# A change to a kernel

A Trainium2 kernel in Tile. Each change is traced through the code before it is run; then its result is given, and at the end why.

## The inputs

The reference program's inputs, by name, type and shape:

~~~text
x: float32 [4, 512, 512]
ctx_2048: float32 [4, 512, 512]
g_xattn: float32 [2]
g_ffn: float32 [2]
L0_xattn_w: float32 [512]
L0_xattn_u: float32 [512]
L0_ffn_w1: float32 [2048, 512]
L0_ffn_w2: float32 [2048, 512]
L0_ffn_w3: float32 [512, 2048]
L1_xattn_wq: float32 [512, 512]
L1_xattn_bq: float32 [512]
L1_xattn_wkv: float32 [1024, 512]
L1_xattn_bkv: float32 [1024]
L1_xattn_wp: float32 [512, 512]
L1_xattn_bp: float32 [512]
L1_ffn_gamma: float32 [512]
L1_ffn_W: float32 [512, 512]
~~~

## The kernel

This version passes the check below. Parts that the changes do not touch are left out, as marked.

~~~python
import math
from itertools import groupby
from contextlib import ExitStack
import concourse.bass as bass
import concourse.tile as tile
from concourse import mybir
from concourse.masks import make_identity
from concourse._compat import with_exitstack
F32 = mybir.dt.float32
F32R = mybir.dt.float32r
BF16 = mybir.dt.bfloat16
I8 = mybir.dt.int8
I32 = mybir.dt.int32
AF = mybir.ActivationFunctionType
ALU = mybir.AluOpType
AX = mybir.AxisListType
PSUM = bass.MemoryType.PSUM
DRAM = bass.MemoryType.DRAM
P = 128
MAGIC = 12582912.0
LN_EPS = 1e-5
RMS_EPS = 1e-6
NEG_INF = -1e38
# ... lines 24 to 45 left out
):
    nc = tc.nc
    NB, T, D = x.shape
    FF = w1.shape[0]
    NT, NC, NF = T // P, D // P, FF // D
    NH, DH = 16, 32
    NP = NH // 2
    QSCALE = 1.0 / math.sqrt(DH)
    GS = 64
    ROWS = 3
    NG = D // GS
    cp = ctx.enter_context(tc.tile_pool(name="const", bufs=1))
    st = ctx.enter_context(tc.tile_pool(name="state", bufs=4))
    sm = ctx.enter_context(tc.tile_pool(name="small", bufs=4))
    ring = ctx.enter_context(tc.tile_pool(name="ring", bufs=5))
    ff = ctx.enter_context(tc.tile_pool(name="ffn", bufs=2))
    wk = ctx.enter_context(tc.tile_pool(name="wkv", bufs=1))
    psum = {}
    dr = ctx.enter_context(tc.tile_pool(name="scratch", bufs=1, space=DRAM))
    ident = cp.tile([P, P], F32, name="ident")
    make_identity(nc, ident)
    identb = cp.tile([P, P], BF16, name="identb")
    nc.vector.tensor_copy(identb, ident)
    ones = cp.tile([P, P], F32, name="ones")
    nc.gpsimd.memset(ones, 1.0)
    comb = cp.tile([P, 2, DH], F32, name="comb")
# ... lines 72 to 78 left out
    magic = cp.tile([P, 2], F32, name="magic")
    nc.gpsimd.memset(magic[:, 0:1], MAGIC)
    nc.gpsimd.memset(magic[:, 1:2], -MAGIC)
    wqT = cp.tile([P, NC, D], BF16, name="wqT")
    wpT = cp.tile([P, NC, D], BF16, name="wpT")
    wfT = cp.tile([P, NC, D], BF16, name="wfT")
    gates = cp.tile([P, 4], F32, name="gates")
    wc = cp.tile([P, NC], F32, name="wc")
    uc = cp.tile([P, NC], F32, name="uc")
    wcn = cp.tile([P, NC], F32, name="wcn")
    ucn = cp.tile([P, NC], F32, name="ucn")
    bqc = cp.tile([P, NC], F32, name="bqc")
    bp_b = cp.tile([P, D], F32, name="bp_b")
    gamma_b = cp.tile([P, D], F32, name="gamma_b")
    sq = cp.tile([P, NC], F32, name="sq")
    swp_b = cp.tile([P, D], F32, name="swp_b")
    coef = cp.tile([P, 4], F32, name="coef")
    wD = [[dr.tile([P, NC, D], F32, name=f"wD{m}_{f}") for f in range(NF)] for m in range(3)]
    cD = [dr.tile([P, NC, T], F32, name=f"cD{b}") for b in range(NB)]
    kD = [[dr.tile([2, P, T], F32, name=f"kD{b}_{g}") for g in range(NC)] for b in range(NB)]
    vD = [dr.tile([P, NT, D], F32, name=f"vD{b}") for b in range(NB)]
    qD = [[dr.tile([2, P, T], F32, name=f"qD{b}_{g}") for g in range(NC)] for b in range(NB)]
    def psum_tile(name, tag, dtype=F32):
        pool, bufs = psum["now"]
        return pool.tile([P, D], dtype, name=name, tag=tag, bufs=bufs[tag])
    def bank(name, dtype=F32):
        return psum_tile(name, "m", dtype)
    def behind(ins, other):
        tc.add_manual_dep(
            ins.ins,
            other.ins.name,
            mybir.DependencyInfo(
                mybir.DependencyClass.NoSync, mybir.DependencyReason.DATA
            ),
        )
    turn = {"on": True}
    def in_turn(ins):
        if "on" in turn:
            if "ahead" in turn:
                behind(ins, turn["ahead"])
            turn["last"] = ins
        return ins
    def next_turn():
        if "last" in turn:
            turn["ahead"] = turn["last"]
    def matmul(*args, **kwargs):
        return in_turn(nc.tensor.matmul(*args, **kwargs))
    def transpose(*args):
        return in_turn(nc.tensor.transpose(*args))
    def blocks(a):
        return a.rearrange("p (c q) -> p c q", q=P)
    def bcast(row):
        return row.unsqueeze(0).to_broadcast([P, row.shape[0]])
    def columns(row):
        return row.rearrange("(c p) -> p c", p=P)
    def rsqrt(v, n):
        half = sm.tile([P, n], I32, name="rs_half", tag="rs_half")
        nc.vector.tensor_scalar(half, v.bitcast(I32), 1, None, ALU.logical_shift_right)
        y = sm.tile([P, n], F32, name="rs_y", tag="rs_y")
# ... lines 138 to 140 left out
        for _ in range(3):
            t = sm.tile([P, n], F32, name="rs_t", tag="rs_t")
            nc.vector.scalar_tensor_tensor(t, y, -0.5, v, ALU.mult, ALU.mult)
            nc.vector.tensor_tensor(t, t, y, ALU.mult)
            y2 = sm.tile([P, n], F32, name="rs_y", tag="rs_y")
# ... lines 146 to 148 left out
    def rsqrt_aside(v, n):
        half = sm.tile([P, n], I32, name="rs_half", tag="rs_half")
        nc.vector.tensor_scalar(half, v.bitcast(I32), 1, None, ALU.logical_shift_right)
        y = sm.tile([P, n], F32, name="rs_y", tag="rs_y")
# ... lines 153 to 155 left out
        for _ in range(3):
            t = sm.tile([P, n], F32, name="rs_t", tag="rs_t")
# ... lines 158 to 160 left out
            y2 = sm.tile([P, n], F32, name="rs_y", tag="rs_y")
# ... lines 162 to 164 left out
    def layernorm(xb, rms=False, tiles=range(NT), pinned=False):
        n = len(tiles)
        mv = sm.tile([P, n, 2], F32, name="mv", tag="mv")
        for i, t in enumerate(tiles):
            s6 = sm.tile([P, 6], F32, name="s6", tag="s6")
# ... lines 170 to 173 left out
        v = sm.tile([P, n], F32, name="ln_v", tag="ln_v")
# ... lines 175 to 180 left out
        r = sm.tile([P, 2, n], F32, name="ln_r", tag="ln_r", bufs=6)
# ... lines 182 to 184 left out
    def centred(dst, xb, r, t):
        nc.scalar.activation(dst, xb[:, t, :], AF.Identity, bias=r[t][1], scale=r[t][0])
    def centred_aside(dst, xb, r, t):
        nc.gpsimd.tensor_scalar(dst, xb[:, t, :], r[t][0], r[t][1], ALU.mult, ALU.add)
    def absmax(dst, src):
        nc.vector.tensor_reduce(dst, src, AX.X, ALU.max, apply_absolute_value=True)
    def quantise(dst, src, rscale, lo, hi=127.0):
        nc.vector.tensor_scalar(src, src, rscale, hi, ALU.mult, ALU.min)
        nc.vector.tensor_scalar(src, src, lo, MAGIC, ALU.max, ALU.add)
        nc.vector.tensor_scalar(dst, src, MAGIC, None, ALU.subtract)
    def int8_scale(s, r, amax):
        nc.vector.tensor_scalar(s, amax, 1.0 / 127.0, 1e-8, ALU.mult, ALU.max)
        nc.vector.reciprocal(r, s)
    def rounded(src, r):
        nc.scalar.activation(src, src, AF.Identity, bias=magic[:, 0:1], scale=r)
    def transposed_rows(dst, src):
        pt = bank("qr_ps")
        for c in range(NC):
            transpose(pt[:, c * P : (c + 1) * P], src[:, c * P : (c + 1) * P], ident)
        nc.scalar.activation(dst, blocks(pt), AF.Identity, bias=magic[:, 1:2])
    def in_steps(chains, delay):
        ahead = []
        for j, chain in enumerate(chains):
            lag = delay * j if isinstance(delay, int) else delay[j]
            ahead += [(k + lag, -j, chain) for k in range(10)]
        for _, group in groupby(sorted(ahead, key=lambda a: a[:2]), key=lambda a: a[0]):
            went = False
            for _, _, chain in group:
                went = next(chain, None) is not None or went
                next_turn()
            if went:
                yield
    def split(half, src, bias):
        nc.scalar.activation(half[:, 0, :], src, AF.Identity, bias=bias)
        nc.vector.scalar_tensor_tensor(
            half[:, 1, :], src, bias, half[:, 0, :].bitcast(F32), ALU.add, ALU.subtract
        )
    def vectors():
        for i, g in enumerate((g_xattn, g_ffn)):
            nc.sync.dma_start(out=gates[:, 2 * i : 2 * i + 2], in_=bcast(g))
        nc.scalar.activation(gates, gates, AF.Tanh)
        with nc.allow_non_contiguous_dma(reason="a few short vectors, once"):
            nc.sync.dma_start(out=wc, in_=columns(wkv_w))
            nc.sync.dma_start(out=uc, in_=columns(wkv_u))
            nc.sync.dma_start(out=bqc, in_=columns(bq))
        nc.vector.tensor_scalar(bqc, bqc, QSCALE, None, ALU.mult)
        nc.vector.tensor_scalar(wcn, wc, -1.0, None, ALU.mult)
        nc.vector.tensor_scalar(ucn, uc, -1.0, None, ALU.mult)
    class Weights:
        def __init__(self, pool):
            self.pool = pool
            self.raw, self.sign, self.wT, self.ints = {}, {}, {}, {}
            self.asum = cp.tile([P, 3, NF, NC], F32, name="asum")
            self.sp = cp.tile([P, NC], F32, name="sp")
        def load(self, key, src):
            wn = self.pool.tile([P, NC, D], F32, name="wn", tag="wn", bufs=2)
            nc.sync.dma_start(out=wn, in_=src.rearrange("(j p) c -> p j c", p=P))
            self.raw[key] = wn
# ... lines 243 to 255 left out
        def fetch(self, m, f):
            cut = slice(f * D, (f + 1) * D)
            self.load((m, f), (w1[cut, :], w2[cut, :], w3[:, cut])[m])
        def magnitudes(self, m, f, after=None):
            wn = self.raw.pop((m, f))
            for j in range(NC):
                ins = nc.scalar.activation(
                    wn[:, j, :],
                    wn[:, j, :],
                    AF.Abs,
                    accum_out=self.asum[:, m, f, j : j + 1],
                )
                if after is not None:
                    behind(ins, after)
        def signs(self, m, f, sums=True):
            sg = self.pool.tile([P, NC, D], BF16, name="sg", tag="sg", bufs=2)
            ins = nc.scalar.activation(sg, self.raw[m, f], AF.Sign)
            if f == 0 and m < 2:
                behind(ins, exps[NC - 1])
            self.sign[m, f] = sg
            if sums:
                self.magnitudes(m, f, ins)
            else:
                del self.raw[m, f]
        def turned(self, m, f):
            wT = ring.tile([P, NC, D], F32R, name="wT", tag="w")
            yield from self.transposed(
                self.sign.pop((m, f)), lambda c: wT[:, c, :], m + f if f else None
            )
            nc.sync.dma_start(out=wD[m][f], in_=wT.bitcast(F32))
            self.wT[m, f] = wT
        def mean_abs(self, sums, count):
            tot = bank("tot_ps")[:, 0:1]
            matmul(tot, lhsT=ones, rhs=sums, start=True, stop=True)
            m = sm.tile([P, 1], F32, name="mean", tag="mean")
            nc.vector.tensor_scalar(m, tot, 1.0 / count, None, ALU.mult)
            return m
        def mean(self, m):
            s = sm.tile([P, 1], F32, name="asum1", tag="asum1")
            nc.vector.tensor_reduce(
                s, self.asum[:, m].rearrange("p f j -> p (f j)"), AX.X, ALU.add
            )
            return self.mean_abs(s, FF * D)
        def up_scales(self):
            nc.vector.tensor_scalar(coef[:, 0:1], self.mean(0), 0.5, None, ALU.mult)
            nc.vector.tensor_tensor(coef[:, 1:2], coef[:, 0:1], self.mean(1), ALU.mult)
        def down_scale(self):
            nc.vector.tensor_tensor(coef[:, 2:3], self.mean(2), gates[:, 2:3], ALU.mult)
        def rounded(self, key):
            wn = self.raw.pop(key)
            am = sm.tile([P, NC], F32, name="w_am", tag="w_am")
            absmax(am, wn)
            s = sq if key == "q" else self.sp
            r = sm.tile([P, NC], F32, name="w_r", tag="w_r")
            int8_scale(s, r, am)
            wi = self.pool.tile([P, NC, D], BF16, name="wi", tag="sg", bufs=2)
            for j in range(NC):
                quantise(wi[:, j, :], wn[:, j, :], r[:, j : j + 1], -127.0)
            self.ints[key] = wi
            if key == "q":
                nc.vector.tensor_scalar(sq, sq, QSCALE, None, ALU.mult)
        def ternary_sums(self):
            wn = self.raw["f"]
            part = sm.tile([P, GS], F32, name="w_part", tag="w_part", bufs=1)
            self.fsum = fsum = cp.tile([P, 1], F32, name="fsum")
            pieces = wn.rearrange("p j c -> p (j c)").rearrange("p (a c) -> p a c", a=GS)
            nc.vector.tensor_reduce(part, pieces, AX.X, ALU.add, apply_absolute_value=True)
            nc.vector.tensor_reduce(fsum, part, AX.X, ALU.add)
        def ternary(self):
            wn = self.raw.pop("f")
            mf = self.mean_abs(self.fsum, D * D)
            nc.vector.tensor_scalar(mf, mf, 1e-5, None, ALU.add)
            nc.vector.tensor_scalar(
                coef[:, 3:4], mf, gates[:, 3:4], 1.0 / 127.0, ALU.mult, ALU.mult
            )
            rf = cp.tile([P, 1], F32, name="rf")
            nc.vector.reciprocal(rf, mf)
            wi = self.pool.tile([P, NC, D], BF16, name="wi", tag="sg", bufs=2)
            for j in range(NC):
                quantise(wi[:, j, :], wn[:, j, :], rf, -1.0, 1.0)
            self.ints["f"] = wi
        def ints_turned(self, key):
            dst = {"q": wqT, "p": wpT, "f": wfT}[key]
            yield from self.transposed(self.ints.pop(key), lambda c: dst[:, c, :], 0)
        def output_scales(self):
            pb = bank("pb_ps")
            for j in range(NC):
                full = self.pool.tile([P, P], F32, name="w_full", tag="w_full", bufs=2)
                nc.vector.tensor_copy(full, self.sp[:, j : j + 1].to_broadcast([P, P]))
                transpose(pb[:, j * P : (j + 1) * P], full, ident)
            nc.vector.tensor_scalar(swp_b, pb, gates[:, 1:2], None, ALU.mult)
            nc.sync.dma_start(out=bp_b, in_=bcast(bp))
            nc.vector.tensor_scalar(bp_b, bp_b, gates[:, 1:2], None, ALU.mult)
    class Context:
        def __init__(self, pool):
            self.pool = pool
            self.bkc = pool.tile([P, NC], F32, name="bkc")
            self.bv_b = gamma_b
            self.wkvT = pool.tile([P, NC, 2 * D], F32, name="wkvT")
            self.cT, self.cn, self.raw = {}, {}, []
            self.second = st.tile([P, NC, T], F32, name="cT1", tag="xb")
        def transposed(self, dst, src):
            pt = bank("ct_ps")
            for c in range(NC):
                transpose(pt[:, c * P : (c + 1) * P], src[:, c * P : (c + 1) * P], ident)
            nc.scalar.copy(dst, blocks(pt))
        def fetch(self, b):
            if b < 2:
                cn = [
                    ff.tile([P, 2, D], F32, name="cn", tag=("xp", "hr")[b], bufs=3 - b)
                    for _ in range(2)
                ]
            else:
                whole = self.pool.tile([P, NC, D], F32, name="cn", tag="wn", bufs=2)
                cn = [whole[:, 2 * h : 2 * h + 2, :] for h in range(2)]
            rows = cond[b].rearrange("(j p) c -> p j c", p=P)
            for h in range(2):
                nc.sync.dma_start(out=cn[h], in_=rows[:, 2 * h : 2 * h + 2, :])
            self.cn[b] = cn
        def load(self, b):
            if b == 1:
                cT = self.second
            else:
                cT = self.pool.tile([P, NC, T], F32, name=f"cT{b}", tag="cT")
            self.cT[b] = cT
            for t in range(NT):
                self.transposed(cT[:, :, t * P : (t + 1) * P], self.cn[b][t // 2][:, t % 2, :])
            del self.cn[b]
            if b > 1:
                nc.sync.dma_start(out=cD[b], in_=cT)
        def weights(self, i):
            wn = ring.tile([P, NC, D], F32, name="wkv_n", tag="w")
            half = wkv[i * D : (i + 1) * D, :]
            nc.sync.dma_start(out=wn, in_=half.rearrange("(j p) c -> p j c", p=P))
            self.raw.append(wn)
            if i:
                return
            with nc.allow_non_contiguous_dma(reason="a short vector, once"):
                nc.sync.dma_start(out=self.bkc, in_=columns(bkv[0:D]))
            nc.sync.dma_start(out=self.bv_b, in_=bcast(bkv[D : 2 * D]))
        def weights_turned(self, i):
            wn = self.raw[i]
            for j in range(NC):
                at = i * D + j * P
                self.transposed(self.wkvT[:, :, at : at + P], wn[:, j, :])
        def keys_values(self, b, tag):
            cT = self.cT[b]
            store = lambda: None
            for g in range(NC):
                kp = psum_tile("k_ps", tag)
# ... lines 406 to 413 left out
                half = self.pool.tile([P, 2, T], F32R, name="k_half", tag="k_half", bufs=2)
# ... lines 415 to 420 left out
            for t in range(NT):
# ... lines 422 to 430 left out
                V = self.pool.tile([P, D], F32, name="V", tag="k_half", bufs=2)
# ... lines 432 to 436 left out
    def load_batch(b):
        xb = st.tile([P, NT, D], F32, name=f"xb{b}", tag="xb")
        rows = x[b].rearrange("(t p) d -> p t d", p=P)
        if b:
            nc.sync.dma_start(out=xb, in_=rows)
        else:
            for t in range(NT):
                nc.sync.dma_start(out=xb[:, t, :], in_=rows[:, t, :])
        return xb
    exps = {}
    def wkv_layer(b, xb):
        kT = wk.tile([P, NC, T], F32, name=f"wk_k{b}", tag="wk_k")
# ... lines 449 to 453 left out
        for t in range(NT):
            if b or t == 0:
                xn = wk.tile([P, D], F32, name="wk_xn", tag="wk_v")
            else:
                xn = ff.tile([P, D], F32, name="wk_xn", tag="ff_a", bufs=3)
# ... lines 459 to 464 left out
        def chunk(c):
            def row(name):
                if b == 0 and c % 3:
                    return ff.tile([P, T + 1], F32, name=name, tag=(None, "ff_a", "xp")[c % 3], bufs=3)
                return wk.tile([P, T + 1], F32, name=name, tag=name)
            if b > 1:
                v = wk.tile([P, T], F32, name="wk_v", tag="wk_v")
# ... lines 472 to 479 left out
            if b == 0 and c < 3:
                e = ring.tile([P, 4, T], F32, name="wk_e", tag="w")
            else:
                e = wk.tile([P, 4, T], F32, name="wk_e", tag="wk_e")
# ... lines 484 to 536 left out
    def grouped(a):
        return a.rearrange("p (g c) -> p g c", c=GS)
    def quantised(src):
        s = sm.tile([P, NG], F32, name="qg_s", tag="qg_s")
        absmax(s, grouped(src))
        nc.vector.tensor_scalar(s, s, 1e-5, 1.0 / 127.0, ALU.max, ALU.mult)
        r = sm.tile([P, NG], F32, name="qg_r", tag="qg_r")
        nc.vector.reciprocal(r, s)
        qi = ff.tile([P, D], I8, name="qg_i", tag="qg_i", bufs=1)
# ... lines 546 to 548 left out
        qb = ff.tile([P, D], BF16, name="qg_b", tag="qg_b", bufs=1)
# ... lines 550 to 554 left out
    def parts(src, tag, bufs, pool=None):
        pt = bank("tp_ps")
        for c in range(NC):
            transpose(pt[:, c * P : (c + 1) * P], src[:, c * P : (c + 1) * P], ident)
        part = (pool or ff).tile([P, 2, D], F32R, name=tag, tag=tag, bufs=bufs)
        nc.scalar.copy(part[:, 0, :], pt)
        nc.vector.tensor_tensor(
            part[:, 1, :], pt, part[:, 0, :].bitcast(F32), ALU.subtract
        )
        return part
    def ffn_layer(xb, made=None):
# ... lines 566 to 568 left out
        def inputs(t):
            xn = ff.tile([P, D], F32, name="ff_xn", tag="ff_a", bufs=3)
            centred(xn, xb, r, t)
            hidden[t] = quantised(xn)
        def inputs_parts(t):
            last = t == 3 and made
            xparts[t] = parts(hidden.pop(t), "xp", 1 if last else 3, made.pool if last else None)
        def weights(m, f):
            if made:
                wT[m, f] = made.wT.pop((m, f))
            else:
                wT[m, f] = ring.tile([P, NC, D], F32R, name="wT", tag="w")
                nc.sync.dma_start(out=wT[m, f].bitcast(F32), in_=wD[m][f])
# ... lines 582 to 596 left out
        def gate(hp):
            z = ff.tile([P, D], F32, name="ff_z", tag="ff_a", bufs=3)
            nc.scalar.activation(z, hp, AF.Tanh, scale=coef[:, 0:1])
            nc.vector.scalar_tensor_tensor(z, z, 1.0, hp, ALU.add, ALU.mult)
            return z
        def gated(t, f, z, hp):
            nc.vector.scalar_tensor_tensor(z, hp, coef[:, 1:2], z, ALU.mult, ALU.mult)
            hidden[t, f] = quantised(z)
        def gate_parts(t, f):
            hparts[t, f] = parts(hidden.pop((t, f)), "hr", 2)
        def down(t, f):
# ... lines 608 to 612 left out
            for c in range(NC):
                for n in range(2):
                    matmul(
                        acc[t],
                        lhsT=part[:, n, c * P : (c + 1) * P],
                        rhs=wT[2, f][:, c, :],
                        start=(f == 0 and c == 0 and n == 0),
                        stop=(f == NF - 1 and c == NC - 1 and n == 1),
                    )
            if f == NF - 1:
# ... lines 623 to 625 left out
                )
        units = [
            (size * k + i, f) for k in range(NT // size) for f in range(NF) for i in range(size)
        ]
        for t in range(size):
# ... lines 631 to 633 left out
            yield
        for t in range(0 if size < NT else NT, size):
            inputs_parts(t)
            yield
        if not made:
            weights(0, 0)
            weights(1, 0)
        for n in range(len(units) + 2):
            now = n < len(units)
            if now:
                t, f = units[n]
                i = t % size
                if i == min(1, size - 1) and not made:
                    weights(2, f)
                after = units[n + 1] if n + 1 < len(units) else None
                if after and after[1] != f and not made:
                    weights(0, after[1])
                z = gate(up(t, f, 0))
            yield
            if n > 1:
                down(*units[n - 2])
            yield
            if size == NT and n + 1 < NT:
                inputs_parts(n + 1)
                next_turn()
            if now:
                gated(t, f, z, up(t, f, 1))
            if now and after and after[1] != f and not made:
                weights(1, after[1])
            yield
            if 0 < n <= len(units):
                gate_parts(*units[n - 1])
            if now and size < NT:
                next_turn()
                if (t, f) in ((0, 1), (1, 2)):
                    inputs(f + 1)
                elif (t, f) in ((1, 1), (1, 3)):
                    inputs_parts(2 if f == 1 else 3)
            if n < len(units) + 1:
                yield
    whole = {}
    def attention_layer(b, xb, pool, tiles=range(NT)):
        lo, n = tiles[0] * P, len(tiles) * P
        alone = b == NB - 1
        if b not in whole:
            whole[b] = (
                pool.tile([P, NC, T], BF16, name="at_xqT", tag="at_xqT", bufs=1),
                pool.tile([P, T], F32, name="at_sxb", tag="at_sxb", bufs=1),
                pool.tile([P, NT, D], F32, name="at_o", tag="at_o", bufs=1),
            )
        xqT, sxb, o_all = whole[b]
        def row(name, dtype=F32):
            return pool.tile([P, D], dtype, name=name, tag="at_row", bufs=ROWS)
        def prepared(t, r):
            xn = row("at_xn")
            centred_aside(xn, xb, r, t)
            s = sm.tile([P, 2], F32, name="at_s", tag="at_s")
            yield True
            absmax(s[:, 0:1], xn)
            int8_scale(s[:, 0:1], s[:, 1:2], s[:, 0:1])
            rounded(xn, s[:, 1:2])
            full = row("at_full")[:, 0:P]
            nc.gpsimd.tensor_scalar(full, ones, s[:, 0:1], None, ALU.mult)
            yield True
            transposed_rows(xqT[:, :, t * P : (t + 1) * P], xn)
            sp = bank("sx_ps")[:, 0:P]
            transpose(sp, full, ident)
            nc.scalar.copy(sxb[:, t * P : (t + 1) * P], sp)
            nc.gpsimd.tensor_tensor(xb[:, t, :], xb[:, t, :], bp_b, ALU.add)
            yield True
        for t in tiles[::2]:
            r = layernorm(xb, tiles=range(t, t + 2))
            yield from in_steps([prepared(t, r), prepared(t + 1, r)], 1)
        qR, kR, V, PT, sums, made, lanes, out_s = {}, {}, {}, {}, {}, {}, {}, {}
        def rows(a):
            return slice(DH * a, DH * (a + 1))
        def project(g):
            qp = bank("q_ps")[:, 0:n]
            for c in range(NC):
                matmul(
                    qp,
                    lhsT=wqT[:, c, g * P : (g + 1) * P],
                    rhs=xqT[:, c, lo : lo + n],
                    start=(c == 0),
                    stop=(c == NC - 1),
                )
            q = row("at_q")[:, 0:n]
            nc.vector.scalar_tensor_tensor(
                q, qp, sq[:, g : g + 1], sxb[:, lo : lo + n], ALU.mult, ALU.mult
            )
            half = [row("at_half", F32R)[:, 0:n] for _ in range(2)]
            bias = bqc[:, g : g + 1]
            nc.scalar.activation(half[0], q, AF.Identity, bias=bias)
            nc.vector.scalar_tensor_tensor(
                half[1], q, bias, half[0].bitcast(F32), ALU.add, ALU.subtract
            )
            for i in range(2):
                nc.sync.dma_start(out=qD[b][g][i, :, lo : lo + n], in_=half[i].bitcast(F32))
        def stack(dst, src, order):
            for a, i in enumerate(order):
                nc.sync.dma_start(
                    out=dst[rows(a), :, :].bitcast(F32),
                    in_=src[i].rearrange("(j p) t -> p j t", p=DH),
                )
        def pair(p):
            return slice(64 * (p % 2), 64 * (p % 2) + 64)
        def fetch_keys(p):
            resident[:] = resident[-1:] + [p]
            kR[p] = pool.tile([P, 2, T], F32R, name="at_kR", tag="at_kR")
            stack(kR[p], kD[b][p // 2][:, pair(p), :], (0, 1, 0, 1))
        def fetch_queries(k):
            p, h = units[k]
            qR[k] = pool.tile([P, 2, 2 * P], F32R, name="at_qR", tag="at_qR", bufs=3)
            at = lo + 2 * P * h
            stack(qR[k], qD[b][p // 2][:, pair(p), at : at + 2 * P], (0, 0, 1, 1))
        def fetch_values(g):
            V[g] = pool.tile([P, NT, P], F32, name="at_V", tag="at_V")
            nc.sync.dma_start(out=V[g], in_=vD[b][:, :, g * P : (g + 1) * P])
        units = [(p, h) for p in range(NP) for h in range(len(tiles) // 2)]
        if alone:
            units[-8:] = [(p, h) for h in range(2) for p in ((4, 5, 6, 7), (7, 4, 5, 6))[h]]
        resident = []
        def next_keys(k):
            for j in range(k + 1, len(units)):
                p = units[j][0]
                if p not in resident:
                    if resident[0] not in [u[0] for u in units[k + 1 : j]]:
                        fetch_keys(p)
                    return
        def scores(k, i, t):
            p, h = units[k]
            if k not in sums:
                sums[k] = sm.tile([P, 2, 2], F32, name="at_sum", tag="at_sum")
            at = t * P
            sp = psum_tile("s_ps", "hp")
            matmul(
                sp, lhsT=qR[k][:, i, at : at + P], rhs=kR[p][:, i, :], start=True, stop=True
            )
            nm = sm.tile([P, 1], F32, name="at_nm", tag="at_nm", bufs=8)
            nc.vector.tensor_reduce(nm, sp, AX.X, ALU.max, negate=True)
            lanes[k, i, t] = pool.tile([P, T], F32, name="at_P", tag="at_P", bufs=6)
            nc.scalar.activation(
                lanes[k, i, t],
                sp,
                AF.Exp,
                bias=nm,
                accum_out=sums[k][:, t, i : i + 1],
            )
        def turned(k, i, t):
            if k not in PT:
                PT[k] = pool.tile([P, 2, NT, 2 * P], F32, name="at_PT", tag="at_PT", bufs=1)
            w = lanes.pop((k, i, t))
            pt = psum_tile("pt_ps", "acc" if alone else "m")
            for m in range(NT):
                transpose(pt[:, m * P : (m + 1) * P], w[:, m * P : (m + 1) * P], ident)
            dst = PT[k][:, i, :, t * P : (t + 1) * P]
            if alone and i:
                made[k] = nc.vector.tensor_copy(dst, blocks(pt))
            else:
                made[k] = nc.scalar.copy(dst, blocks(pt))
        def values(k):
            p, h = units[k]
            acc = bank("o_ps")[:, 0 : 2 * P]
            for m in range(2):
                for i in range(2):
                    for a in range(2):
                        mm = matmul(
                            acc[rows(2 * i + a), :],
                            lhsT=V[p // 2][:, 2 * a + m, rows(2 * (p % 2) + i)],
                            rhs=PT[k][:, i, 2 * a + m, :],
                            start=(m == 0),
# ... lines 805 to 808 left out
            out_s[k] = pool.tile([P, 2 * P], F32, name="at_os", tag="at_os", bufs=1)
            nc.scalar.copy(out_s[k], acc)
        def collect(k):
            p, h = units[k]
            os = out_s.pop(k)
            pt = bank("ot_ps")[:, 0:P]
            for t in range(2):
                matmul(
                    pt[:, t * 64 : (t + 1) * 64],
                    lhsT=os[:, t * P : (t + 1) * P],
                    rhs=comb.rearrange("p i d -> p (i d)"),
                    start=True,
                    stop=True,
                )
            rt = sm.tile([P, 2, 2], F32, name="at_rt", tag="at_rt")
            nc.vector.reciprocal(rt, sums.pop(k))
            at = tiles[0] + 2 * h
            nc.vector.tensor_tensor(
                o_all[:, at : at + 2, p * 64 : p * 64 + 64].rearrange(
                    "p t (i d) -> p t i d", d=DH
                ),
                pt.rearrange("p (t i d) -> p t i d", i=2, d=DH),
                rt.unsqueeze(3).to_broadcast([P, 2, 2, DH]),
                ALU.mult,
            )
        project(0)
        fetch_keys(0)
        fetch_values(0)
        fetch_queries(0)
        yield
        project(1)
        fetch_queries(1)
        yield
        def project_out(t):
            s = sm.tile([P, 2], F32, name="at_s", tag="at_s")
            o = o_all[:, t, :]
            absmax(s[:, 0:1], o)
            int8_scale(s[:, 0:1], s[:, 1:2], s[:, 0:1])
            rounded(o, s[:, 1:2])
            yield True
            oqT = pool.tile([P, NC, P], BF16, name="at_oqT", tag="at_oqT")
            transposed_rows(oqT, o)
            yield True
            pp = bank("p_ps")
            for c in range(NC):
                matmul(
                    pp, lhsT=oqT[:, c, :], rhs=wpT[:, c, :], start=(c == 0), stop=(c == NC - 1)
                )
            y = row("at_y")
            nc.vector.scalar_tensor_tensor(y, pp, s[:, 0:1], swp_b, ALU.mult, ALU.mult)
            (nc.vector if alone else nc.gpsimd).tensor_tensor(
                xb[:, t, :], xb[:, t, :], y, ALU.add
            )
            yield True
        def together(chains):
            for _ in chains[0]:
                for chain in chains[1:]:
                    next(chain, None)
                next_turn()
                yield True
        def end(ts):
            yield from together([project_out(t) for t in ts])
            means, scale = statistics(xb, ts)
            yield from together([ternary(b, xb, pool, t, means, scale) for t in ts])
        ahead, behind_it = end((0, 1)), end((2, 3))
        def aside(k, i):
            for _ in range({(-3, 1): 1, (-2, 1): 1, (-1, 0): 2}.get((k - len(units), i), 0)):
                if alone:
                    next_turn()
                    next(ahead)
        for k in range(len(units) + 2):
            now, before = k < len(units), 0 < k <= len(units)
            for i in range(2):
                if now:
                    scores(k, i, 0)
            yield
            if k > 1:
                values(k - 2)
            next_turn()
            for i in range(2):
                if before:
                    turned(k - 1, i, 0)
            aside(k, 0)
            yield
            for i in range(2):
                if now:
                    scores(k, i, 1)
            yield
            for i in range(2):
                if before:
                    turned(k - 1, i, 1)
            next_turn()
            if k > 1:
                collect(k - 2)
            if now:
                p, h = units[k]
                next_keys(k)
                if h == 0 and p % 2 == 0 and p // 2 + 2 < NC:
                    next_turn()
                    project(p // 2 + 2)
                if p % 2 and h == (0 if alone else 1) and p // 2 + 1 < NC:
                    fetch_values(p // 2 + 1)
                if k + 2 < len(units):
                    fetch_queries(k + 2)
            aside(k, 1)
            yield
        if alone:
            for one in (ahead, behind_it, ahead):
                next_turn()
                next(one)
                yield
            yield from behind_it
        else:
            yield from in_steps([project_out(t) for t in tiles], 1)
    def statistics(xb, tiles):
        n = len(tiles)
        mv = sm.tile([P, n, 2], F32, name="mv", tag="mv")
        for i, t in enumerate(tiles):
            s6 = sm.tile([P, 6], F32, name="s6", tag="s6")
            nc.vector.bn_stats(s6, xb[:, t, :])
            nc.vector.bn_aggr(mv[:, i, :], s6)
        v = sm.tile([P, n], F32, name="ln_v", tag="ln_v")
        nc.vector.tensor_scalar(v, mv[:, :, 1], LN_EPS, RMS_EPS, ALU.add, ALU.mult)
        nc.vector.tensor_tensor(v, v, mv[:, :, 1], ALU.add)
        y = rsqrt_aside(v, n)
        m = sm.tile([P, n], F32, name="ln_m", tag="ln_m")
        nc.vector.tensor_scalar(m, mv[:, :, 0], -1.0, None, ALU.mult)
        at = {t: slice(i, i + 1) for i, t in enumerate(tiles)}
        return {t: m[:, at[t]] for t in tiles}, {t: y[:, at[t]] for t in tiles}
    def ternary(b, xb, pool, t, r, scale=None):
        last = b == NB - 1
        xn = pool.tile([P, D], F32, name="tf_xn", tag="at_row", bufs=ROWS)
        s = sm.tile([P, 3], F32, name="tf_s", tag="tf_s")
        if last:
            nc.vector.scalar_tensor_tensor(
                xn, xb[:, t, :], r[t], gamma_b, ALU.add, ALU.mult
            )
            absmax(s[:, 0:1], xn)
            nc.vector.tensor_scalar(s[:, 0:1], s[:, 0:1], scale[t], 1e-5, ALU.mult, ALU.add)
        else:
            centred_aside(xn, xb, r, t)
            nc.gpsimd.tensor_tensor(xn, xn, gamma_b, ALU.mult)
            yield True
            absmax(s[:, 0:1], xn)
            nc.vector.tensor_scalar(s[:, 0:1], s[:, 0:1], 1e-5, None, ALU.add)
        nc.vector.reciprocal(s[:, 1:2], s[:, 0:1])
        if last:
            nc.vector.tensor_scalar(
                s[:, 1:2], s[:, 1:2], scale[t], 127.0, ALU.mult, ALU.mult
            )
        else:
            nc.vector.tensor_scalar(s[:, 1:2], s[:, 1:2], 127.0, None, ALU.mult)
        nc.vector.tensor_tensor(s[:, 2:3], s[:, 0:1], coef[:, 3:4], ALU.mult)
        rounded(xn, s[:, 1:2])
        yield True
        xT = pool.tile([P, NC, P], BF16, name="tf_xT", tag="at_oqT")
        transposed_rows(xT, xn)
        yield True
        fp = bank("f_ps")
        for c in range(NC):
            matmul(fp, lhsT=xT[:, c, :], rhs=wfT[:, c, :], start=(c == 0), stop=(c == NC - 1))
        xt = xb[:, t, :]
        nc.vector.scalar_tensor_tensor(xt, fp, s[:, 2:3], xt, ALU.mult, ALU.add)
        nc.sync.dma_start(out=out[b, t * P : (t + 1) * P, :], in_=xt)
        yield True
    def ternary_layer(b, xb, pool):
        r = layernorm(xb, rms=True)
        yield from in_steps([ternary(b, xb, pool, t, r) for t in range(NT)], 1)
    def next_batch(b):
        xs[b] = load_batch(b)
        yield
        yield from wkv_layer(b, xs[b])
    def late(make):
        yield from make()
    def place(line):
        k = line["step"]
        for start, end, steps in line["parts"]:
            if k < steps:
                at = start + (end - start) * k / steps
                return (math.floor(at * SLOTS) + 0.8) / SLOTS if line["aside"] else at
            k -= steps
        return end
    def run(until):
        while lines:
            now = min(lines, key=place)
            if place(now) > until:
                return
            try:
                next(now["gen"])
                now["step"] += 1
                next_turn()
            except StopIteration:
                lines.remove(now)
    lines = []
    SLOTS = NT * NF + 1
    def line(gen, *parts, aside=False):
        lines.append({"gen": gen, "parts": parts, "step": 0, "aside": aside})
    xs = {}
    with (
        tc.tile_pool(name="boot", bufs=1) as boot,
        tc.tile_pool(name="boot_ps", bufs=1, space=PSUM) as boot_ps,
    ):
# ... lines 1011 to 1013 left out
        def event(place, *calls):
            def once():
                for call in calls:
                    call()
                yield
            line(once(), (place, place, 1))
        def at_us(us):
            return 0.3 * us / 88.0
        def at_unit(n):
            return 0.3 + 0.67 * n / 16.0
        xs[0] = load_batch(0)
        vectors()
        context.weights(0)
        context.fetch(0)
        context.weights(1)
        context.fetch(1)
        line(
            wkv_layer(0, xs[0]),
            (at_us(3.0), at_us(9.0), 4),
            (at_us(11.0), at_us(15.0), 4),
# ... lines 1034 to 1058 left out
        ):
            event(at_us(fetch), lambda m=m, f=f: made.fetch(m, f))
            do = made.magnitudes if f else made.signs
            event(at_us(use), lambda m=m, f=f, do=do: do(m, f))
        for m, us in ((0, 49.0), (1, 58.0)):
            line(made.turned(m, 0), (at_us(us), at_us(us + 8.0), 4))
        event(at_unit(-0.05), made.up_scales)
        for m, f, load, sign, end in (
            (2, 0, -0.4, 0.5, 1.6),
            (0, 1, 0.5, 1.5, 2.6),
# ... lines 1069 to 1076 left out
        ):
            event(at_unit(load), lambda m=m, f=f: made.fetch(m, f))
            event(at_unit(sign), lambda m=m, f=f: made.signs(m, f, m == 2))
            line(made.turned(m, f), (at_unit(end - 0.8), at_unit(end + 0.1), 4))
        event(at_unit(12.0), made.down_scale)
        for b, load, over, start in ((2, 0.7, 2.0, 3.6), (3, 9.0, 9.75, 9.8)):
            event(at_unit(load), lambda b=b: context.fetch(b))
            event(at_unit(over), lambda b=b: context.load(b))
            line(
                late(lambda b=b: context.keys_values(b, "m")),
                (at_unit(start + 0.2), at_unit(start + 6.0), 8),
            )
        for key, w, load in (("q", wq, 11.0), ("p", wp, 12.1), ("f", wf, 13.3)):
            event(at_unit(load), lambda key=key, w=w: made.load(key, w))
            if key == "f":
                event(at_unit(load + 0.8), made.ternary_sums)
                event(at_unit(load + 1.2), made.ternary)
            else:
                event(at_unit(load + 1.0), lambda key=key: made.rounded(key))
            line(made.ints_turned(key), (at_unit(load + 1.6), at_unit(load + 2.4), 4))
        event(at_unit(14.7), made.output_scales)
        line(
            late(lambda: ffn_layer(xs[0], made)),
            (at_us(67.0), at_us(70.0), 3),
            (at_us(76.0), at_us(76.0), 1),
            (at_unit(0), at_unit(16), 64),
            (at_unit(16), at_unit(16.4), 7),
        )
        line(next_batch(1), (at_unit(0.5), at_unit(0.5), 1), (at_unit(0.6), at_unit(0.6), 1), (at_unit(2.0), at_unit(5.0), 4), (at_unit(5.0), at_unit(14.0), 32))
        for b in (2, 3):
            line(
                next_batch(b),
                (b - 1.0 - 4.2 / SLOTS, b - 1.0 - 4.2 / SLOTS, 1),
                (b - 1.0 - 3.2 / SLOTS, b - 1.0 - 3.2 / SLOTS, 1),
                (b - 1.0 + 1.8 / SLOTS, b - 1.0 + 5.8 / SLOTS, 4),
                (b - 1.0 + 5.05 / SLOTS, b - 1.0 + 13.05 / SLOTS, 32),
            )
        run(0.99)
    nc.sync.dma_start(out=gamma_b, in_=bcast(gamma))
    ps = ctx.enter_context(tc.tile_pool(name="ps", bufs=1, space=PSUM))
    psum["now"] = ps, {"m": 3, "hp": 3, "acc": 2}
    at = ctx.enter_context(tc.tile_pool(name="att", bufs=2))
    for b in range(NB):
        if b:
            early = (0.99, 1.0, 4) if b == 1 else (b - 0.19, b - 0.1, 3), (b - 0.08, b, 1)
            line(
                late(lambda b=b: ffn_layer(xs[b])),
                *((early[0],) if b == 1 else early),
                (b, b + 16 / SLOTS, 64),
                (b + 16 / SLOTS, b + 17.75 / SLOTS, 7),
            )
        start = b + 1 + 4.95 / SLOTS
        end = start + 18 / SLOTS
        line(
            late(lambda b=b: attention_layer(b, xs[b], at)),
            (b + 1.0 if b == 0 else b + 0.7, b + 1.03 if b == 0 else b + 0.9, 4),
            (b + 1 + 1.7 / SLOTS, b + 1 + 3.7 / SLOTS, 4),
            (b + 1 + 3.75 / SLOTS, b + 1 + 4.35 / SLOTS, 2),
            (start, end, 72),
            (end, end + 2.4 / SLOTS, 6),
            (end + 2.4 / SLOTS, end + 3.4 / SLOTS, 4),
        )
        if b < NB - 1:
            line(
                late(lambda b=b: ternary_layer(b, xs[b], at)),
                (end + (3 if b < NB - 2 else 4.5) / SLOTS, end + (8 if b < NB - 2 else 12) / SLOTS, 7),
                aside=True,
            )
    run(NB + 9)
_INS = [
    "x",
    "ctx_2048",
    "g_xattn",
    "g_ffn",
# ... lines 1151 to 1164 left out
def kernel(**inputs):
    import numpy as _np
    import concourse.bacc as _bacc
    from concourse.bass_utils import run_bass_kernel_spmd as _run
    nc = _bacc.Bacc("TRN2", target_bir_lowering=False, num_devices=1)
    arrays, args = {}, []
    for name in _INS:
        a = _np.ascontiguousarray(inputs[name])
        arrays[f"in_{name}_dram"] = a
        args.append(
            nc.dram_tensor(
# ... lines 1176 to 1179 left out
    args.append(nc.dram_tensor("out_0_dram", shape, F32, kind="ExternalOutput").ap())
# ... lines 1181 to 1185 left out
~~~

## The check

Each version is built for the chip and then run in the instruction-level simulator with its race detector on. The run must end, and the outputs must be finite and agree with the reference within bounds. A version can fail by a data race, a semaphore race, a deadlock, NaN or inf, wrong values, a read of memory that it has not written, or a refusal by the build. The simulator fills memory that was never written with NaN and refuses most reads of bytes that still belong to an earlier tile. Tile gives a tile its slot at its first write; tiles of one tag take their slots in the order in which the code first writes them, while other ready work may be reordered; a deadlock over slots is found when the kernel is built.

## Change 1, to the kernel above

~~~diff
--- before.py
+++ after.py
@@ -340,9 +340,11 @@
         def output_scales(self):
             pb = bank("pb_ps")
             for j in range(NC):
-                full = self.pool.tile([P, P], F32, name="w_full", tag="w_full", bufs=2)
-                nc.vector.tensor_copy(full, self.sp[:, j : j + 1].to_broadcast([P, P]))
-                transpose(pb[:, j * P : (j + 1) * P], full, ident)
+                transpose(
+                    pb[:, j * P : (j + 1) * P],
+                    self.sp[:, j : j + 1].to_broadcast([P, P]),
+                    ident,
+                )
             nc.vector.tensor_scalar(swp_b, pb, gates[:, 1:2], None, ALU.mult)
             nc.sync.dma_start(out=bp_b, in_=bcast(bp))
             nc.vector.tensor_scalar(bp_b, bp_b, gates[:, 1:2], None, ALU.mult)
@@ -692,12 +694,10 @@
             absmax(s[:, 0:1], xn)
             int8_scale(s[:, 0:1], s[:, 1:2], s[:, 0:1])
             rounded(xn, s[:, 1:2])
-            full = row("at_full")[:, 0:P]
-            nc.gpsimd.tensor_scalar(full, ones, s[:, 0:1], None, ALU.mult)
             yield True
             transposed_rows(xqT[:, :, t * P : (t + 1) * P], xn)
             sp = bank("sx_ps")[:, 0:P]
-            transpose(sp, full, ident)
+            transpose(sp, s[:, 0:1].to_broadcast([P, P]), ident)
             nc.scalar.copy(sxb[:, t * P : (t + 1) * P], sp)
             nc.gpsimd.tensor_tensor(xb[:, t, :], xb[:, t, :], bp_b, ALU.add)
             yield True
@@ -738,7 +738,6 @@
         def pair(p):
             return slice(64 * (p % 2), 64 * (p % 2) + 64)
         def fetch_keys(p):
-            resident[:] = resident[-1:] + [p]
             kR[p] = pool.tile([P, 2, T], F32R, name="at_kR", tag="at_kR")
             stack(kR[p], kD[b][p // 2][:, pair(p), :], (0, 1, 0, 1))
         def fetch_queries(k):
@@ -749,17 +748,9 @@
         def fetch_values(g):
             V[g] = pool.tile([P, NT, P], F32, name="at_V", tag="at_V")
             nc.sync.dma_start(out=V[g], in_=vD[b][:, :, g * P : (g + 1) * P])
-        units = [(p, h) for p in range(NP) for h in range(len(tiles) // 2)]
-        if alone:
-            units[-8:] = [(p, h) for h in range(2) for p in ((4, 5, 6, 7), (7, 4, 5, 6))[h]]
-        resident = []
-        def next_keys(k):
-            for j in range(k + 1, len(units)):
-                p = units[j][0]
-                if p not in resident:
-                    if resident[0] not in [u[0] for u in units[k + 1 : j]]:
-                        fetch_keys(p)
-                    return
+        halves = len(tiles) // 2
+        ahead = 3 - halves
+        units = [(p, h) for p in range(NP) for h in range(halves)]
         def scores(k, i, t):
             p, h = units[k]
             if k not in sums:
@@ -832,13 +823,23 @@
                 ALU.mult,
             )
         project(0)
-        fetch_keys(0)
-        fetch_values(0)
-        fetch_queries(0)
+        if not alone:
+            fetch_keys(0)
+            fetch_values(0)
+            fetch_queries(0)
         yield
         project(1)
-        fetch_queries(1)
+        if not alone:
+            fetch_queries(1)
         yield
+        if alone:
+            fetch_keys(0)
+            fetch_queries(0)
+            yield
+            fetch_keys(1)
+            fetch_values(0)
+            fetch_queries(1)
+            yield
         def project_out(t):
             s = sm.tile([P, 2], F32, name="at_s", tag="at_s")
             o = o_all[:, t, :]
@@ -866,16 +867,11 @@
                     next(chain, None)
                 next_turn()
                 yield True
-        def end(ts):
+        def end():
+            ts = tiles
             yield from together([project_out(t) for t in ts])
             means, scale = statistics(xb, ts)
             yield from together([ternary(b, xb, pool, t, means, scale) for t in ts])
-        ahead, behind_it = end((0, 1)), end((2, 3))
-        def aside(k, i):
-            for _ in range({(-3, 1): 1, (-2, 1): 1, (-1, 0): 2}.get((k - len(units), i), 0)):
-                if alone:
-                    next_turn()
-                    next(ahead)
         for k in range(len(units) + 2):
             now, before = k < len(units), 0 < k <= len(units)
             for i in range(2):
@@ -888,7 +884,6 @@
             for i in range(2):
                 if before:
                     turned(k - 1, i, 0)
-            aside(k, 0)
             yield
             for i in range(2):
                 if now:
@@ -902,22 +897,19 @@
                 collect(k - 2)
             if now:
                 p, h = units[k]
-                next_keys(k)
-                if h == 0 and p % 2 == 0 and p // 2 + 2 < NC:
-                    next_turn()
-                    project(p // 2 + 2)
-                if p % 2 and h == (0 if alone else 1) and p // 2 + 1 < NC:
+                if h == 0:
+                    if p + ahead < NP:
+                        fetch_keys(p + ahead)
+                    if p % 2 == 0 and p // 2 + 2 < NC:
+                        next_turn()
+                        project(p // 2 + 2)
+                if h == halves - 1 and p % 2 and p // 2 + 1 < NC:
                     fetch_values(p // 2 + 1)
                 if k + 2 < len(units):
                     fetch_queries(k + 2)
-            aside(k, 1)
             yield
         if alone:
-            for one in (ahead, behind_it, ahead):
-                next_turn()
-                next(one)
-                yield
-            yield from behind_it
+            yield from end()
         else:
             yield from in_steps([project_out(t) for t in tiles], 1)
     def statistics(xb, tiles):
@@ -937,7 +929,11 @@
         return {t: m[:, at[t]] for t in tiles}, {t: y[:, at[t]] for t in tiles}
     def ternary(b, xb, pool, t, r, scale=None):
         last = b == NB - 1
-        xn = pool.tile([P, D], F32, name="tf_xn", tag="at_row", bufs=ROWS)
+        free = b > NB - 3
+        if free:
+            xn = ff.tile([P, D], F32, name="tf_xn", tag="ff_a", bufs=3)
+        else:
+            xn = pool.tile([P, D], F32, name="tf_xn", tag="at_row", bufs=ROWS)
         s = sm.tile([P, 3], F32, name="tf_s", tag="tf_s")
         if last:
             nc.vector.scalar_tensor_tensor(
@@ -961,7 +957,10 @@
         nc.vector.tensor_tensor(s[:, 2:3], s[:, 0:1], coef[:, 3:4], ALU.mult)
         rounded(xn, s[:, 1:2])
         yield True
-        xT = pool.tile([P, NC, P], BF16, name="tf_xT", tag="at_oqT")
+        if free:
+            xT = ring.tile([P, NC, P], BF16, name="tf_xT", tag="w")
+        else:
+            xT = pool.tile([P, NC, P], BF16, name="tf_xT", tag="at_oqT")
         transposed_rows(xT, xn)
         yield True
         fp = bank("f_ps")
@@ -1127,20 +1126,45 @@
             )
         start = b + 1 + 4.95 / SLOTS
         end = start + 18 / SLOTS
-        line(
-            late(lambda b=b: attention_layer(b, xs[b], at)),
-            (b + 1.0 if b == 0 else b + 0.7, b + 1.03 if b == 0 else b + 0.9, 4),
-            (b + 1 + 1.7 / SLOTS, b + 1 + 3.7 / SLOTS, 4),
-            (b + 1 + 3.75 / SLOTS, b + 1 + 4.35 / SLOTS, 2),
-            (start, end, 72),
-            (end, end + 2.4 / SLOTS, 6),
-            (end + 2.4 / SLOTS, end + 3.4 / SLOTS, 4),
-        )
         if b < NB - 1:
             line(
+                late(lambda b=b: attention_layer(b, xs[b], at)),
+                (b + 1.0 if b == 0 else b + 0.7, b + 1.03 if b == 0 else b + 0.9, 4),
+                (b + 1 + 1.7 / SLOTS, b + 1 + 3.7 / SLOTS, 4),
+                (b + 1 + 3.75 / SLOTS, b + 1 + 4.35 / SLOTS, 2),
+                (start, end, 72),
+                (end, end + (2.4 if b < NB - 2 else 3.6) / SLOTS, 6),
+            )
+            line(
                 late(lambda b=b: ternary_layer(b, xs[b], at)),
-                (end + (3 if b < NB - 2 else 4.5) / SLOTS, end + (8 if b < NB - 2 else 12) / SLOTS, 7),
+                *(
+                    ((end + 3 / SLOTS, end + 8 / SLOTS, 7),)
+                    if b < NB - 2
+                    else ((end + 4 / SLOTS, end + 11 / SLOTS, 7),)
+                ),
                 aside=True,
+            )
+            continue
+        def on(n):
+            return b + 1 + (3.951 + n) / SLOTS
+        for h in range(2):
+            n = 8 * h + 0.001 * h
+            rows, queries = (
+                ((b + 0.7, b + 0.9, 4), (b + 15.8 / SLOTS, b + 17.8 / SLOTS, 2)),
+                ((on(0.8), on(4.8), 4), (on(4.9), on(5.7), 2)),
+            )[h]
+            line(
+                late(lambda b=b, h=h: attention_layer(b, xs[b], at, range(2 * h, 2 * h + 2))),
+                rows,
+                queries,
+                (on(n - 2.15 + h * 0.95), on(n - 0.19), 1),
+                (on(n - 0.19), on(n - 0.19), 1),
+                (on(n), on(n + 10), 40),
+                *(
+                    ((on(n + 9.8), on(n + 12.8), 6),)
+                    if h
+                    else ((on(9.8), on(9.8), 1), (on(12.0), on(15.0), 3), (on(15.9), on(17.9), 2))
+                ),
             )
     run(NB + 9)
 _INS = [
~~~

### Trace

1. Hunks in order.
 - `output_scales`: drops `w_full` and its copy; the transpose reads `self.sp[:, j : j + 1].to_broadcast([P, P])`.
 - `prepared`: drops `at_full`; the transpose reads a broadcast of `s[:, 0:1]` (tag `at_s`).
 - `fetch_keys`, `next_keys`, `units`: `resident` goes; `halves = len(tiles) // 2`, `ahead = 3 - halves`.
 - Prologue: for `alone`, two extra yields hold the first key, value and query fetches.
 - `end` and `aside`: the tail runs after the loop over all of `tiles`.
 - Key, projection and value fetch conditions in the loop.
 - `ternary`: for b > 1, `xn` moves to `ff_a` and `xT` to the ring tag `w`.
 - Schedule: batch 2's output projection is spread over 3.6 slots; batch 3 becomes two lines, tiles 0-1 and 2-3.

2. Broadcast operands. `self.sp` is written by `made.rounded("p")` at unit 13.1, and `output_scales` runs at 14.7. `s[:, 0:1]` is written by `int8_scale` one step before its transpose. The partition dim remains dim 0 with 128 rows; only the free step becomes 0. The SBUF text of the Trainium skill makes later dims plain element steps, so such a read stays inside the row. Dtype is F32, as is `ident`. Nothing printed refuses it.

3. Step counts for batch 3. `prepared` twice through `in_steps(..., 1)` gives 4 yields; two projections 2; the new prologue 2; the loop has 8 units, (8+2)*4 = 40; `end` gives 3+3 = 6. The parts are 4, 2, 1, 1, 40, 6 for both halves (1+3+2 for half 0). They match.

4. Places, in units of 1/17 past 4.0 (b = 3): `on(n)` is 3.951+n. Half 0's loop starts at 3.951, a quarter slot per step. Half 1's rows are at 4.751, 5.751, 6.751, 7.751; its prologue at `on(6.801)` and `on(7.811)`; its loop from `on(8.001)`.

5. Do two slots of `at_kR` suffice? Half 0 fetches key k+2 at `on(k+0.75)`, after the scores of k at `on(k)` and `on(k+0.5)`. Key 7 is fetched at `on(5.75)`. Half 1's key 0 at `on(6.801)` takes key 6's slot, whose last scores are at `on(6.5)`; key 1 at `on(7.811)` follows key 7's scores at `on(7.5)`. Closed by those places.

6. `at_V`: half 1's `fetch_values(0)` at `on(7.811)` takes the slot of V2, last read by `values(5)` at `on(7.25)`. `at_qR` with three slots: half 1's q0 at `on(6.801)` takes q5's slot, finished at `on(5.5)`. `at_PT`, one slot: half 0's `values(7)` comes at `on(9.25)`, half 1's first `turned` at `on(9.251)`. `at_P`: at `on(8.001)` four lanes are outstanding, plus two makes six. All fit.

7. What about `at_o`, `bufs=1`? `o_all` of batch 3 takes its slot at its first write, in `collect(0)`: iteration 2, fourth step, `on(2.75)` = 6.701. Batch 2's `o_all` is read by `project_out`. Its loop ends at 3+22.95/17, that is 5.95. Six steps over 3.6 fall at 5.95, 6.55, 7.15, 7.75, 8.35, 8.95. Chain 3's first part (`absmax`, `rounded`) is at 7.75 and its `transposed_rows(oqT, o)` at 8.35. So the new tile's first write stands in the code before the old tile's last reads. In the passing version the write was at 4.95+2.75 = 7.70 and the last read at 5.95+4*0.4 = 7.55, the safe order.

8. Is that fatal, or merely a wait? The vector write in `collect` can wait while ready work goes ahead, unless it holds something the readers need. It holds `pt = bank("ot_ps")`, a bank of tag `m`, which has 3. `collect(0)` keeps one from 6.701; `collect(1)`, at `on(3.75)` = 7.701, keeps another. Both wait for the transposes at 8.35. One bank remains, if nothing else is stuck.

9. Is another `m` bank stuck? Look at `at_row`, three slots (`ROWS = 3`). Half 1's rows write `at_xn` for tile 2 at 4.751 and for tile 3 at 5.751. Their last readers are the transposes in the third part: 6.751 for tile 2, 7.751 for tile 3. In between, at 6.701, half 0 has k = 2: p = 2, `p % 2 == 0 and p // 2 + 2 < NC` gives `project(3)`. It needs `at_q` and two `at_half`.
 - `at_q` takes the third slot, and `q_ps` is freed.
 - `half[0]` takes tile 2's slot after 6.751.
 - `half[1]` reads `q` and `half[0]`, so neither frees first; it waits for tile 3's `xn`, whose transposes are at 7.751.

10. Next in tag order after `half[1]` is batch 2's `y = row("at_y")`, of chain 0's third part at 7.15. Its matmuls filled `pp = bank("p_ps")`, which stays held until `y` is written. Hence from 7.15 one `m` bank waits for the 7.751 transposes.

11. The sequence of `m` banks:
 - 6.701: `ot_ps` of `collect(0)`, held; `q_ps`, freed.
 - 6.751: `qr_ps` and `sx_ps` of tile 2, freed, since batch 3's `xqT` and `sxb` already have their slots.
 - 7.15: chain 1's `qr_ps`, freed; chain 0's `p_ps`, held for `y`.
 - 7.201: `o_ps` of `values(1)`, copied to `out_s` and freed.
 - 7.701: `ot_ps` of `collect(1)`, held for `o_all`.
 - 7.75: chain 2's `qr_ps` of batch 2's `project_out` wants a bank.
 - 7.751: `transposed_rows` of tile 3 wants `qr_ps`.
 At 7.75 all three are held. The two `ot_ps` need transposes placed at 8.35; `p_ps` needs transposes placed at 7.751. Both need an `m` bank first. The cycle is closed.

12. Can reordering break it? Tiles of one tag are first written in code order, so tile 3's `qr_ps` cannot pass `collect(1)`'s `ot_ps`. `in_turn` also puts each matmul behind the last one of the previous turn, and `run` calls `next_turn()` after each step. The scores' `hp` banks and the `acc` banks of `turned` give back no `m` bank. The omitted lines of `values` (805 to 808) lie inside its matmul call and around it; the verdict does not rest on them.

13. Remaining places. In `ternary`, `xn` is [P, D] F32 in `ff_a` and `xT` a smaller tile in ring slots, after the last feed-forward pass or among its last users. Its first use for batch 2 is at 9.95, later than the cycle.

14. Weighing: operands, counts and most rings hold. The early start of half 0 against the stretched batch 2 tail sets `o_all`'s new first write before the old tile's last reads, and with `ROWS = 3` all three `m` banks become mutually blocked. Forecast: a slot deadlock, found as the kernel is built. The lesser risk is a refusal of the zero-step transposes.

Verdict before the run: it deadlocks (chance of passing: 12 in 100).

### Result

The version deadlocked.

~~~text
DeadlockException: Deadlock detected!
Tile at_o_9384 (needed by I-10695, InstTensorTensor from kernel.py::817) is waiting for a slot of tag 'at_o' (without tag= or offset=, a tile's tag is its name) of pool 'att' (bufs=1); all of that tag's slots are held by at_o_6830.
Tile at_half_10709 (needed by I-10711, InstTensorScalarPtr from kernel.py::727) is waiting for a slot of tag 'at_row' of pool 'att' (bufs=3); all of that tag's slots are held by at_half_10708, at_q_10706, at_xn_10605.
Tile at_s_10832 (needed by I-10833, InstTensorReduce from kernel.py::190) is waiting for a slot of tag 'at_s' (without tag= or offset=, a tile's tag is its name) of pool 'small' (bufs=4); all of that tag's slots are held by at_s_10607, at_s_10612, at_s_10666, at_s_10746.
Tile qr_ps_10838 (needed by I-10839, InstMatmult from kernel.py::127) is waiting for a slot of tag 'm' of pool 'ps' (bufs=3); all of that tag's slots are held by ot_ps_10690, ot_ps_10814, p_ps_10758.
Tile at_kR_10944 (needed by I-10945, InstDMACopy from kernel.py::734) is waiting for a slot of tag 'at_kR' (without tag= or offset=, a tile's tag is its name) of pool 'att' (bufs=2); all of that tag's slots are held by at_kR_10696, at_kR_10820.
Tile at_V_11060 (needed by I-11061, InstDMACopy from kernel.py::750) is waiting for a slot of tag 'at_V' (without tag= or offset=, a tile's tag is its name) of pool 'att' (bufs=2); all of that tag's slots are held by at_V_10598, at_V_10825.
Tile at_qR_11062 (needed by I-11063, InstDMACopy from kernel.py::734) is waiting for a slot of tag 'at_qR' (without tag= or offset=, a tile's tag is its name) of pool 'att' (bufs=3); all of that tag's slots are held by at_qR_10714, at_qR_10827, at_qR_10949.
If the tiles on a line above must be live at the same time, raise bufs= for their tag or give some of them another tag.
  line 1205, in kernel: with tile.TileContext(nc) as tc:
~~~

## Trying a fix

Steps 7 to 11 hold this fault: at_o_9384 waits for at_o_6830, so ot_ps_10690 and ot_ps_10814 stay held; at_half_10709 waits behind at_xn_10605, which holds p_ps_10758. qr_ps_10838 then finds no m bank. Batch 3's o_all needs its own slot.

~~~diff
--- before.py
+++ after.py
@@ -682,5 +682,7 @@
                 pool.tile([P, NC, T], BF16, name="at_xqT", tag="at_xqT", bufs=1),
                 pool.tile([P, T], F32, name="at_sxb", tag="at_sxb", bufs=1),
-                pool.tile([P, NT, D], F32, name="at_o", tag="at_o", bufs=1),
+                ring.tile([P, NT, D], F32, name="at_o", tag="w")
+                if alone
+                else pool.tile([P, NT, D], F32, name="at_o", tag="at_o", bufs=1),
             )
         xqT, sxb, o_all = whole[b]
~~~

After the last feed-forward pass the five ring slots are idle and as large as o_all, so no space is added. Both ot_ps banks drain. At 7.75 and 7.751 only two p_ps banks wait for y, which leaves the third for qr_ps; tile 3's transposes then free at_row and at_s. Four ring slots remain for tf_xT. The remaining risks are the zero-step transposes and a miscounted slot in the late overlap. Chance of passing: 82 in 100.

The patched version passed the check.

The run confirms that a separate slot for batch 3's `o_all` cures the fault for the check; the patched version was not run on a chip. Nothing of the change is given up, and the overlap stays. One ring slot is held until batch 3's last `project_out` reads. The `at_row` wait is still there, and its margin in `m` banks was not tested alone. "idle" holds at `o_all`'s first write; batch 2's `tf_xT` tiles enter the ring later.

## Why change 1 failed

The check's rule decides the case: a tile takes its slot at its first write, and with `bufs=1` a new tile's first write must not stand before the old tile's last reads if the work that then waits leaves those reads no bank. Before the change, batch 3's loop began a slot later and batch 2's tail was shorter, so the write at 7.70 followed the read at 7.55.

On a chip. The build stops while the instructions are being ordered, so no program exists and nothing reaches a chip.

The trace in hindsight. The forecast was right. Step 7 decided it, by setting 6.701 against 8.35, and steps 8 to 11 hold.

Step 13 is false in "first use for batch 2 is at 9.95": that line has `aside=True`, and `place` makes it floor(77.95) + 0.8 = 77.8, that is 9.8. It is still after 7.75.

The trace missed `at_s` as a further full tag. The result settles step 12: no reordering broke the cycle. Step 14's doubt about zero-step transposes is settled for this check by the patched version, which keeps them and passed. No verdict rested on left-out lines.

To carry over. When a change starts one batch's work earlier or stretches the previous batch's tail, compare the first write of each tile with the last read of the tile whose slot it takes, in code order, then list the PSUM banks and ring slots held by whatever must wait.
